# A change to a kernel

A Trainium2 kernel in raw Bass. Each change is traced through the code before it is run; then its result is given, and at the end why.

## The inputs

From the reference program:

~~~python
kernel_name = 'mk_prb_d1_jaxref_r8_f050e0'
~~~

The reference program's inputs, by name, type and shape:

~~~text
L0_attn_x: float32 [2, 1024, 128]
L0_attn_Wq: float32 [128, 128]
L0_attn_Wk: float32 [128, 128]
L0_attn_Wv: float32 [128, 128]
L0_attn_g_scale: float32 []
L0_ffn_g1: float32 [128]
L0_ffn_g2: float32 [128]
L0_ffn_wq: float32 [128, 128]
L0_ffn_wk: float32 [128, 32]
L0_ffn_wv: float32 [128, 32]
L0_ffn_wo: float32 [128, 128]
L0_ffn_gate: float32 [128, 4]
L0_ffn_w1: float32 [4, 128, 384]
L0_ffn_w2: float32 [4, 384, 128]
L0_ffn_w3: float32 [4, 128, 384]
~~~

## The kernel

This version passes the check below. Parts that the changes do not touch are left out, as marked.

~~~python
from contextlib import ExitStack
import concourse.bass as bass
from concourse import mybir
F32 = mybir.dt.float32
BF16 = mybir.dt.bfloat16
ALU = mybir.AluOpType
ACT = mybir.ActivationFunctionType
AX = mybir.AxisListType
ds = bass.ds
P = 128
BATCH, SEQ, DIM = 2, 1024, 128
TILES = BATCH * SEQ // P
SEQ_TILES = SEQ // P
CT = 4
CHUNKS = TILES // CT
CHUNK = CT * P
HEADS, KV_HEADS, HD = 16, 4, 8
GROUP = 4
GROUPS = HEADS // GROUP
ITERS = BATCH * GROUPS
PARTS = 4
HEAD_COLS = PARTS * HD
WINDOW = 3 * HD
TERMS = 3 * WINDOW
BIAS_ROW = 96
Q_WINDOWS, K_WINDOWS = (0, 0, HD), (0, HD, 0)
QK_HEADS = 2 * HEADS
ROPE_HEADS = HEADS + KV_HEADS
QK_COLS, ROPE_COLS, V_COLS = 2 * DIM, ROPE_HEADS * HD, DIM + KV_HEADS * HD
EXPERTS, HIDDEN = 4, 384
HT = HIDDEN // P
LN_EPS, RMS_EPS, NORM_EPS = 1e-5, 1.1920928955078125e-07, 1e-12
MASKED = -1e30
BIG = 3e38
BANK = 512
SLOT = 2 * BANK
COS_STEPS = [(j, h, 1) for j in range(SEQ_TILES) for h in range(GROUP)]
CAUSAL_STEPS = ([(j, h, 1) for j in range(4) for h in range(GROUP)]
                + [(j, h, 2) for j in (4, 5) for h in (0, 2)] + [(6, 0, 4), (7, 0, 4)])
STEPS = len(COS_STEPS) + len(CAUSAL_STEPS)
MAX_PIECES = [(t, p) for t in range(SEQ_TILES) for p in range(1 + t // 4)]
COS_JOBS = ([("out_causal", 0, 0), ("out_causal", 1, 0)]
            + [("max", h, n) for h in (0, 1) for n in range(len(MAX_PIECES))] + [("neg_max", 0, 0)]
            + [("max", h, n) for h in (2, 3) for n in range(len(MAX_PIECES))] + [("neg_max", 1, 0)])
CAUSAL_JOBS = [("cos", 0, 0), ("cos", 1, 0), ("out_cos", 0, 0), ("out_cos", 1, 0), ("key", 0, 0), ("query", 0, 0)]
MAX_STEPS = 26
COS_ISSUED = ([0, 0, 0, 1, 2] + [2 + -(-(len(COS_JOBS) - 3) * (i + 1) // MAX_STEPS) for i in range(MAX_STEPS)]
              + [len(COS_JOBS)])
CAUSAL_ISSUED = [1, 2, 2, 2, 2, 2, 3, 4, 5] + [6] * (len(CAUSAL_STEPS) - 9)
JOBS = len(COS_JOBS) + len(CAUSAL_JOBS)
FIRST_JOBS = 4
assert STEPS % 2 == 0 and JOBS % 2 == 0 and FIRST_JOBS % 2 == 0
TILE_CREDIT = 2 * SEQ_TILES
RES_CREDIT = 3
LAID = {"q_cos": 48 * GROUP, "k_cos": 48 * GROUP, "query0": 96, "query1": 96, "key": 48, "neg_max0": 16, "neg_max1": 16}
def build(nc, x, wq_cos, wk_cos, wv_cos, g_scale, g1, g2, wq, wk, wv, wo, gate, w1, w2, w3,
          cos_table, sin_table, out):
    ctx = ExitStack()
    with ctx:
        def sb(name, shape, dt=F32):
            return ctx.enter_context(nc.sbuf_tensor(name, shape, dt))
        def sem(name):
            return ctx.enter_context(nc.semaphore(name))
# ... lines 64 to 87 left out
        q_cos_t = sb("q_cos_t", [P, GROUP, SEQ], BF16)
        k_cos_t = sb("k_cos_t", [P, GROUP, SEQ], BF16)
        q_causal_t = sb("q_causal_t", [P, GROUP, SEQ], BF16)
        k_causal_t = sb("k_causal_t", [P, SEQ], BF16)
# ... lines 92 to 102 left out
        room = probs[:, :, :, :].rearrange("p a h s -> p (a h s)")
        def part(start, size):
            return room[:, start:start + size]
        xn_stage = part(0, CHUNK)
# ... lines 107 to 126 left out
        ps = ctx.enter_context(nc.psum_tensor("ps", [P, 8, BANK], F32))
        acc = ps[:, 4:6, :]
        aux = [ps[:, 6 + i, :] for i in range(2)]
        aux_b = [a.bitcast(BF16) for a in aux]
        def slot(n):
            return ps[:, 2 * (n % 2):2 * (n % 2) + 2, :].rearrange("p b n -> p (b n)")
        s_x = [sem(f"x_landed{i}") for i in range(CHUNKS)]
        s_wqkv, s_small, s_w_rest, s_rope_t = sem("wqkv_landed"), sem("small_landed"), sem("rest_landed"), sem("tables_landed")
        s_const, s_clear, s_rows = sem("constants_made"), sem("buffers_cleared"), sem("rows_cleared")
        s_wscaled = sem("weights_scaled")
        s_dve0, s_stats, s_root0 = sem("dve_steps_stats"), sem("stats_made"), sem("roots_made")
        s_xn, s_xn_saved = sem("xn_staged"), sem("xn_saved")
        s_xt_ps, s_xt, s_proj = sem("xt_in_psum"), sem("xt_ready"), sem("projected")
        s_sq, s_vc, s_nsq, s_nroot = sem("squares_ready"), sem("v_copied"), sem("norm_squares_ready"), sem("norms_ready")
        s_dve1, s_rin, s_rope = sem("dve_steps_proj"), sem("rope_input_ready"), sem("rope_steps")
        s_again = sem("high_parts_again")
        s_hi, s_mid, s_res, s_lo = sem("high_parts"), sem("middle_parts"), sem("residues"), sem("low_parts")
        s_sc, s_pr = sem("scores_ready"), sem("probs_ready")
        s_pv, s_accfree = sem("key_tiles_used"), sem("acc_copied")
# ... lines 146 to 152 left out
        block = ctx.enter_context(nc.Block())
        def step_view(n, j, heads, causal):
            s = slot(n)
            if not causal or j < 4:
                return s[:, (j * P if causal else 0):SEQ].unsqueeze(1)
            width = SEQ - j * P
            if heads == 2:
                return s.rearrange("p (h n) -> p h n", h=2)[:, :, 0:width]
            return s[:, 0:heads * width].rearrange("p (h n) -> p h n", h=heads)
        @block.sync
        def _(sp):
            for c in range(CHUNKS):
                b, t0 = divmod(c * CT, SEQ_TILES)
                src = x[b, t0 * P:(t0 + CT) * P, :].rearrange("(t p) d -> p t d", p=P)
                dst = x_tok[:, c * CHUNK:(c + 1) * CHUNK].rearrange("p (t d) -> p t d", t=CT)
                sp.dma_start(dst, src).then_inc(s_x[c], 16)
            sp.dma_start(w_1[:, :, :], w1.rearrange("e i h -> i e h")).then_inc(s_w_rest, 16)
            sp.dma_start(w_3[:, :, :], w3.rearrange("e i h -> i e h")).then_inc(s_w_rest, 16)
            sp.dma_start(w_2[:, :, :], w2.rearrange("e (h i) d -> i (e h) d", i=P)).then_inc(s_w_rest, 16)
            sp.dma_start(w_o[:, :], wo).then_inc(s_w_rest, 16)
            sp.dma_start(w_gate[:, :], gate).then_inc(s_w_rest, 16)
            def lay_out(signal, src, dst, windows, heads):
                for h in heads:
                    for w, row in enumerate(windows):
                        sp.dma_start(dst[w * WINDOW:(w + 1) * WINDOW, h, :],
                                     parts_t[src][h * HEAD_COLS + row:h * HEAD_COLS + row + WINDOW, :])\
                          .then_inc(s_laid[signal], 16)
            def lay_out_cos(base):
                sp.wait_ge(s_free, base + 3)
                lay_out("q_cos", "q_cos", q_cos_t, Q_WINDOWS, range(GROUP))
                sp.wait_ge(s_free, base + 4)
                lay_out("k_cos", "k_cos", k_cos_t, K_WINDOWS, range(GROUP))
            sp.wait_ge(s_rows, 4)
            lay_out_cos(0)
            with sp.Fori(0, ITERS) as it:
                base = it * JOBS + FIRST_JOBS
                sp.wait_ge(s_free, base + 2)
                sp.wait_ge(s_sc, it * STEPS + 1)
                lay_out("key", "key", k_causal_t[:, :].unsqueeze(1), K_WINDOWS, range(1))
                lay_out("query0", "query", q_causal_t, Q_WINDOWS, (0, 1))
                lay_out("query1", "query", q_causal_t, Q_WINDOWS, (2, 3))
                for a in range(2):
                    sp.wait_ge(s_free, base + (COS_JOBS.index(("neg_max", a, 0)) + 3))
                    sp.dma_start(q_causal_t[BIAS_ROW:BIAS_ROW + 1, 2 * a:2 * a + 2, :], neg_max_t[:, a, :])\
                      .then_inc(s_laid[f"neg_max{a}"], 16)
                lay_out_cos(base + len(COS_JOBS))
            for name in ("q_cos", "k_cos"):
                sp.wait_ge(s_laid[name], (ITERS + 2) * LAID[name])
            for c in range(CHUNKS):
                b, t0 = divmod(c * CT, SEQ_TILES)
                dst = out[b, t0 * P:(t0 + CT) * P, :].rearrange("(t p) d -> p t d", p=P)
                sp.wait_ge(s_f3["y_used"], (c + 1) * EXPERTS + 2)
                sp.dma_start(dst, x_tok[:, c * CHUNK:(c + 1) * CHUNK].rearrange("p (t d) -> p t d", t=CT))\
                  .then_inc(s_f3["stored"], 16)
            sp.wait_ge(s_f3["stored"], 16 * CHUNKS)
        @block.gpsimd
        def _(pool):
# ... lines 210 to 216 left out
                                   base=0, pattern=[[-1, P]], channel_multiplier=1).then_inc(s_const, 1)
            pool.affine_select(out=mask_q[:, :], in_=mask_q[:, :], compare_op=ALU.is_ge, fill=MASKED,
                               base=0, pattern=[[-1, P]], channel_multiplier=1).then_inc(s_const, 1)
            pool.affine_select(out=mask_k[:, :], in_=mask_k[:, :], compare_op=ALU.is_ge, fill=MASKED,
                               base=0, pattern=[[1, P]], channel_multiplier=-1).then_inc(s_const, 1)
            pool.memset(v_cos_pad[:, :, :, HD:], 0.0).then_inc(s_clear, 1)
            pool.memset(v_causal_pad[:, :, HD:], 0.0).then_inc(s_clear, 1)
            pool.memset(neg_piece[:, :, :, :], BIG).then_inc(s_clear, 1)
            pool.memset(out_t[:, 1, :], 1.0).then_inc(s_clear, 1)
            pool.wait_ge(s_clear, 6)
            pool.memset(v_cos_pad[:, :, :, HD:HD + 1], 1.0).then_inc(s_clear, 1)
            pool.memset(v_causal_pad[:, :, HD:HD + 1], 1.0).then_inc(s_clear, 1)
            pool.wait_ge(s_rope_t, 32)
            with pool.Fori(0, CHUNKS) as c:
                pool.wait_ge(s_xn, CT * c + CT)
                pool.tensor_copy(xn[:, ds(c * CHUNK, CHUNK)], xn_stage).then_inc(s_xn_saved, 1)
                pool.wait_ge(s_rin, c + 1)
                pool.wait_ge(s_lo, 2 * c + 1)
                heads = CT * ROPE_HEADS
                table = ds((c % 2) * CT * HD, CT * HD)
                cos_c = cos_t[:, table].rearrange("p (t d) -> p t d", t=CT)
                sin_c = sin_t[:, table].rearrange("p (t d) -> p t d", t=CT)
# ... lines 239 to 249 left out
                pool.tensor_tensor(rope_a, rope_a, rope_b, ALU.add).then_inc(s_rope, 1)
                for n, (flat, count) in enumerate(((parts_cos, CT * QK_HEADS), (parts_rope, CT * ROPE_HEADS))):
                    pool.wait_ge(s_hi, 2 * c + (n + 1))
                    words = flat[:, ds(c * (count * HEAD_COLS), count * HEAD_COLS)].bitcast(F32)\
                        .rearrange("p (h w) -> p h w", w=HEAD_COLS // 2)
                    pool.tensor_copy(words[:, :, 3 * HD // 2:], words[:, :, 0:HD // 2]).then_inc(s_again, 1)
            with pool.Fori(0, ITERS) as it:
                b, g = it // GROUPS, it % GROUPS
                pool.wait_ge(s_pv, it * (2 * SEQ_TILES) + (TILE_CREDIT - SEQ_TILES))
# ... lines 259 to 269 left out
            pool.wait_ge(s_free, 2 + FIRST_JOBS + ITERS * JOBS + 2)
            with pool.Fori(0, CHUNKS) as c:
                b, t0 = c // 2, (c % 2) * CT
                pool.wait_ge(s_f1["t_ps"], c + 1)
# ... lines 274 to 286 left out
        def _(act):
            for n, (dst, src) in enumerate((
                    (w_qk[:, 0:128], wq_cos), (w_qk[:, 128:256], wk_cos), (w_qk[:, 256:384], wq),
                    (w_qk[:, 384:416], wk), (w_v[:, 0:128], wv_cos), (w_v[:, 128:160], wv))):
                act.dma_start(dst, src).then_inc(s_wqkv, 16)
            act.dma_start(g1_col[:, :], g1).then_inc(s_small, 16)
            act.dma_start(g2_col[:, :], g2).then_inc(s_small, 16)
            act.dma_start(g_col[:, :], g_scale).then_inc(s_small, 16)
            act.dma_start(cos_t[:, :], cos_table).then_inc(s_rope_t, 16)
            act.dma_start(sin_t[:, :], sin_table).then_inc(s_rope_t, 16)
            act.wait_ge(s_stats, 1)
            act.activation(roots[:, :, :], roots[:, :, :], ACT.Sqrt).then_inc(s_root0, 1)
            with act.Fori(0, CHUNKS) as c:
                act.wait_ge(s_xt_ps, c + 1)
                act.wait_ge(s_proj, c + 1)
                act.activation(xn_t, ps[:, 6, :], ACT.Copy).then_inc(s_xt, 1)
                act.wait_ge(s_proj, c + 2)
                act.wait_ge(s_nsq, c + 1)
                act.activation(squares.rearrange("p (t n) -> p t n", t=CT), ps[:, 0:CT, 0:QK_COLS],
                               ACT.Square).then_inc(s_sq, 1)
                v_ps = ps[:, 4:6, 0:2 * V_COLS].rearrange("p b (t n) -> p b t n", t=2)
                act.activation(v_cos[:, ds(c * CHUNK, CHUNK)].rearrange("p (b t n) -> p b t n", b=2, t=2),
                               v_ps[:, :, :, 0:DIM], ACT.Copy).then_inc(s_vc, 1)
                act.wait_ge(s_nsq, c + 2)
                act.activation(norms, norms, ACT.Sqrt).then_inc(s_nroot, 1)
                a_parts = parts_cos[:, ds(c * (CT * QK_HEADS * HEAD_COLS), CT * QK_HEADS * HEAD_COLS)]\
                    .rearrange("p (h s d) -> p h s d", s=PARTS, d=HD)
                r_parts = parts_rope[:, ds(c * (CT * ROPE_HEADS * HEAD_COLS), CT * ROPE_HEADS * HEAD_COLS)]\
                    .rearrange("p (h s d) -> p h s d", s=PARTS, d=HD)
                unit_h = unit.rearrange("p (h d) -> p h d", d=HD)
                rope_h = rope_a.rearrange("p (h d) -> p h d", d=HD)
                act.wait_ge(s_res, 3 * c + (RES_CREDIT + 1))
                act.activation(a_parts[:, :, 0, :], unit_h, ACT.Copy).then_inc(s_hi, 1)
                act.wait_ge(s_rope, 4 * c + 4)
                act.activation(r_parts[:, :, 0, :], rope_h, ACT.Copy).then_inc(s_hi, 1)
                act.wait_ge(s_res, 3 * c + (RES_CREDIT + 2))
                act.activation(a_parts[:, :, 1, :], unit_h, ACT.Copy).then_inc(s_mid, 1)
                act.wait_ge(s_res, 3 * c + (RES_CREDIT + 3))
                act.activation(r_parts[:, :, 1, :], rope_h, ACT.Copy).then_inc(s_mid, 1)
            with act.Fori(0, ITERS) as it:
                for n, (j, h, heads) in enumerate(COS_STEPS + CAUSAL_STEPS):
                    causal = n >= len(COS_STEPS)
                    tile = j + SEQ_TILES * causal
                    if h == 0:
                        act.wait_ge(s_pv, it * (2 * SEQ_TILES) + (tile - 1 + TILE_CREDIT))
                    act.wait_ge(s_sc, it * STEPS + (n + 2))
                    first = j * P if causal else 0
                    act.activation(probs[:, j % 2, h:h + heads, first:SEQ], step_view(n, j, heads, causal),
                                   ACT.Exp).then_inc(s_pr, 1)
            with act.Fori(0, CHUNKS) as c:
                act.wait_ge(s_f1["t_ps"], c + 2)
                act.wait_ge(s_f1["wo"], c + 1)
# ... lines 339 to 343 left out
            act.activation(sum_sq[:, :], sum_sq[:, :], ACT.Sqrt).then_inc(s_f2["root"], 1)
            with act.Fori(0, CHUNKS) as c:
                act.wait_ge(s_f2["t_ps"], c + 1)
                act.wait_ge(s_f2["gate"], c + 1)
# ... lines 348 to 351 left out
            act.activation(g_exp[:, :, :], logits[:, :, :], ACT.Exp).then_inc(s_f2["exp"], 1)
            with act.Fori(0, CHUNKS) as c:
                for k in range(EXPERTS * HT):
                    act.wait_ge(s_f3["up"], c * (EXPERTS * HT) + (k + 1))
# ... lines 356 to 358 left out
        def _(dve):
            step0 = [0]
            def link(ins):
                step0[0] += 1
                ins.then_inc(s_dve0, 1)
                dve.wait_ge(s_dve0, step0[0])
            for s, n in ((s_proj, 1), (s_nsq, 1), (s_lo, 1), (s_res, RES_CREDIT), (s_sc, 1), (s_pr, 2), (s_pv, TILE_CREDIT),
                         (s_free, 2), (s_accfree, 1), (s_f1["t_ps"], 1), (s_f1["wo"], 1), (s_f1["x1"], 1),
                         (s_f1["ssq"], 1), (s_f2["gate"], 1), (s_f2["t"], 1), (s_f2["logits"], 1),
                         (s_f3["h"], 2), (s_f3["y"], 2), (s_f3["y_used"], 2)):
                dve.sem_inc(s, n)
            for name, n in LAID.items():
                dve.sem_inc(s_laid[name], n)
            for t in (q_cos_t, k_cos_t, q_causal_t):
                dve.memset(t[64:P, :, :], 0.0).then_inc(s_rows, 1)
            dve.memset(k_causal_t[64:P, :], 0.0).then_inc(s_rows, 1)
            dve.wait_ge(s_rows, 4)
            dve.memset(k_causal_t[BIAS_ROW:BIAS_ROW + 1, :], 1.0).then_inc(s_clear, 1)
            dve.memset(parts_rope[:, TILES * ROPE_HEADS * HEAD_COLS:], 0.0).then_inc(s_clear, 1)
            for t in range(TILES):
                dve.wait_ge(s_x[t // CT], 16)
                ins = dve.bn_stats(stat[:, t, :], x_tok[:, t * DIM:(t + 1) * DIM])
            link(ins)
            dve.tensor_tensor(s_mean[:, :], stat[:, :, 1], stat[:, :, 4], ALU.add).then_inc(s_dve0, 1)
            dve.tensor_tensor(s_diff[:, :], stat[:, :, 1], stat[:, :, 4], ALU.subtract).then_inc(s_dve0, 1)
            step0[0] += 2
            link(dve.tensor_tensor(s_var[:, :], stat[:, :, 2], stat[:, :, 5], ALU.add))
# ... lines 386 to 394 left out
            dve.wait_ge(s_wqkv, 96)
            dve.wait_ge(s_small, 48)
            dve.tensor_scalar(w_qk[:, 256:384], w_qk[:, 256:384], g1_col[:, :], float(HD) ** -0.5,
                              ALU.mult, ALU.mult).then_inc(s_wscaled, 1)
            dve.tensor_scalar(w_qk[:, 384:416], w_qk[:, 384:416], g1_col[:, :], None, ALU.mult).then_inc(s_wscaled, 1)
            dve.tensor_scalar(w_v[:, DIM:V_COLS], w_v[:, DIM:V_COLS], g1_col[:, :], None, ALU.mult)\
               .then_inc(s_wscaled, 1)
            dve.wait_ge(s_root0, 1)
            link(dve.reciprocal(scales[:, :, :], roots[:, :, :]))
            with dve.Fori(0, CHUNKS) as c:
                for t in range(CT):
                    dve.tensor_scalar(xn_stage[:, t * DIM:(t + 1) * DIM],
                                      x_tok[:, ds(c * CHUNK + t * DIM, DIM)],
                                      s_mean[:, ds(c * CT + t, 1)], scales[:, 0, ds(c * CT + t, 1)],
                                      ALU.subtract, ALU.mult).then_inc(s_xn, 1)
                r1 = scales[:, 1, ds(c * CT, CT)]
                dve.wait_ge(s_sq, c + 1)
                dve.tensor_reduce(norms, squares.rearrange("p (h d) -> p h d", d=HD), AX.X, ALU.add)\
                   .then_inc(s_nsq, 1)
                dve.tensor_tensor(rope_in.rearrange("p (t n) -> p t n", t=CT), ps[:, 0:CT, QK_COLS:QK_COLS + ROPE_COLS],
                                  r1.unsqueeze(2).to_broadcast([P, CT, ROPE_COLS]), ALU.mult).then_inc(s_rin, 1)
                v_ps = ps[:, 4:6, 0:2 * V_COLS].rearrange("p b (t n) -> p b t n", t=2)
                dve.wait_ge(s_vc, c + 1)
                dve.tensor_tensor(v_causal[:, ds(c * (CT * KV_HEADS * HD), CT * KV_HEADS * HD)]
                                  .rearrange("p (b t n) -> p b t n", b=2, t=2), v_ps[:, :, :, DIM:V_COLS],
# ... lines 420 to 424 left out
                dve.reciprocal(inv_norms, norms).then_inc(s_dve1, 1)
                dve.wait_ge(s_dve1, 4 * c + 3)
                inv_q = inv_norms.rearrange("p (t h) -> p t h", t=CT)[:, :, 0:HEADS]
                dve.tensor_scalar(inv_q, inv_q, g_col[:, :], None, ALU.mult).then_inc(s_dve1, 1)
                dve.wait_ge(s_dve1, 4 * c + 4)
                dve.tensor_tensor(unit.rearrange("p (t h d) -> p t h d", t=CT, d=HD),
                                  ps[:, 0:CT, 0:QK_COLS].rearrange("p t (h d) -> p t h d", d=HD),
                                  inv_norms.rearrange("p (t h) -> p t h", t=CT).unsqueeze(3)
                                  .to_broadcast([P, CT, QK_HEADS, HD]), ALU.mult).then_inc(s_res, 1)
                a_parts = parts_cos[:, ds(c * (CT * QK_HEADS * HEAD_COLS), CT * QK_HEADS * HEAD_COLS)]\
                    .rearrange("p (h s d) -> p h s d", s=PARTS, d=HD)
                r_parts = parts_rope[:, ds(c * (CT * ROPE_HEADS * HEAD_COLS), CT * ROPE_HEADS * HEAD_COLS)]\
                    .rearrange("p (h s d) -> p h s d", s=PARTS, d=HD)
                unit_h = unit.rearrange("p (h d) -> p h d", d=HD)
                rope_h = rope_a.rearrange("p (h d) -> p h d", d=HD)
                dve.wait_ge(s_hi, 2 * c + 1)
                dve.tensor_tensor(unit_h, unit_h, a_parts[:, :, 0, :], ALU.subtract).then_inc(s_res, 1)
                dve.wait_ge(s_hi, 2 * c + 2)
                dve.tensor_tensor(rope_h, rope_h, r_parts[:, :, 0, :], ALU.subtract).then_inc(s_res, 1)
                dve.wait_ge(s_mid, 2 * c + 1)
                dve.tensor_tensor(a_parts[:, :, 2, :], unit_h, a_parts[:, :, 1, :], ALU.subtract).then_inc(s_lo, 1)
                dve.wait_ge(s_mid, 2 * c + 2)
                dve.tensor_tensor(r_parts[:, :, 2, :], rope_h, r_parts[:, :, 1, :], ALU.subtract).then_inc(s_lo, 1)
                dve.wait_ge(s_lo, 2 * c + 3)
                dve.wait_ge(s_xn_saved, c + 1)
            def empty_slot(base, index, kind, a, b, it):
                k = index % 2
                dve.wait_ge(s_fill, base + (index + 1))
                if kind in ("cos", "query", "key"):
                    name = ("q_cos", "k_cos")[a] if kind == "cos" else kind
                    rows = HEAD_COLS if kind == "key" else P
                    for signal in ("query0", "query1") if kind == "query" else (name,):
                        dve.wait_ge(s_laid[signal], (it + 1) * LAID[signal])
                    dve.tensor_copy(parts_t[name][0:rows, :], aux_b[k][0:rows, :]).then_inc(s_free, 1)
                elif kind == "neg_max":
                    dve.wait_ge(s_laid[f"neg_max{a}"], (it + 1) * LAID[f"neg_max{a}"])
                    dve.tensor_copy(neg_max_t[:, a, :], aux_b[k][0:2 * SEQ_TILES, 0:P]).then_inc(s_free, 1)
                elif kind == "max":
                    t, piece = MAX_PIECES[b]
                    width = min((t + 1) * P - piece * BANK, BANK)
                    dve.tensor_reduce(neg_piece[:, a, t, piece:piece + 1], aux[k][:, 0:width], AX.X, ALU.max,
                                      negate=True).then_inc(s_free, 1)
            def normalise(base, index, step, dst):
                k = index % 2
                o = aux[k].rearrange("p (t h d) -> p t h d", t=CT, h=GROUP)
                dve.wait_ge(s_fill, base + (index + 1))
                dve.reciprocal(recip[:, k, :, :], o[:, :, :, HD]).then_inc(s_norm, 1)
                dve.wait_ge(s_norm, step)
                dve.tensor_tensor(dst.rearrange("p (t h d) -> p t h d", t=CT, h=GROUP), o[:, :, :, 0:HD],
                                  recip[:, k, :, :].unsqueeze(3).to_broadcast([P, CT, GROUP, HD]),
                                  ALU.mult).then_inc(s_free, 1)
            def copy_acc(which, tiles_done):
                dve.wait_ge(s_pv, tiles_done)
                dve.tensor_copy(out_t[:, which, :], acc.rearrange("p b n -> p (b n)")).then_inc(s_accfree, 1)
            cols, half_cols = SEQ_TILES * 32, CT * 32
            for n, (kind, a) in enumerate((("cos", 0), ("cos", 1), ("key", 0), ("query", 0))):
                empty_slot(0, n, kind, a, 0, 0)
            with dve.Fori(0, ITERS) as it:
                base = it * JOBS
                tiles = it * (2 * SEQ_TILES)
                for n, (kind, a, b) in enumerate(COS_JOBS):
                    if kind == "out_causal":
                        normalise(base, FIRST_JOBS + n, it * 4 + (a + 1),
                                  att_causal[:, ds(it * cols + a * half_cols, half_cols)])
                    else:
                        empty_slot(base, FIRST_JOBS + n, kind, a, b, it)
                    if kind == "max" and b == len(MAX_PIECES) - 1:
                        dve.wait_ge(s_free, base + (FIRST_JOBS + n + 1 + 2))
                        dve.tensor_tensor(neg_max[:, a, :], neg_piece[:, a, :, 0], neg_piece[:, a, :, 1],
                                          ALU.min).then_inc(s_negmax, 1)
                for n, (kind, a, b) in enumerate(CAUSAL_JOBS):
                    if n == 2:
                        copy_acc(0, tiles + (SEQ_TILES + TILE_CREDIT))
# ... lines 498 to 501 left out
                    else:
                        empty_slot(base, index, kind, a, b, it + 1)
                copy_acc(1, tiles + (2 * SEQ_TILES + TILE_CREDIT))
            for a in range(2):
                normalise(ITERS * JOBS, FIRST_JOBS + a, ITERS * 4 + (a + 1),
                          att_causal[:, ITERS * cols + a * half_cols:ITERS * cols + (a + 1) * half_cols])
            with dve.Fori(0, CHUNKS) as c:
                chunk = ds(c * CHUNK, CHUNK)
                dve.wait_ge(s_f1["wo"], c + 2)
# ... lines 511 to 515 left out
                dve.tensor_reduce(sum_sq[:, ds(c * CT, CT)], f_stage.rearrange("p (t d) -> p t d", t=CT),
                                  AX.X, ALU.add).then_inc(s_f1["ssq"], 1)
            dve.wait_ge(s_f1["ssq"], CHUNKS + 1)
            dve.tensor_scalar(sum_sq[:, :], sum_sq[:, :], 1.0 / DIM, RMS_EPS, ALU.mult, ALU.add)\
               .then_inc(s_f2["ms"], 1)
            dve.wait_ge(s_f2["root"], 1)
            dve.reciprocal(s_var[:, :], sum_sq[:, :]).then_inc(s_f2["r2"], 1)
            dve.wait_ge(s_f2["r2"], 1)
            with dve.Fori(0, CHUNKS) as c:
                dve.wait_ge(s_f2["gate"], c + 1)
                dve.tensor_tensor(f_stage.rearrange("p (t d) -> p t d", t=CT),
# ... lines 527 to 530 left out
                dve.tensor_copy(logits[:, ds(c * CT, CT), :],
                                ps[:, 1, 0:CT * EXPERTS].rearrange("p (t e) -> p t e", t=CT)).then_inc(s_f2["logits"], 1)
            dve.wait_ge(s_f2["logits"], CHUNKS + 1)
            steps2 = [0]
            def link2(ins):
                steps2[0] += 1
                ins.then_inc(s_f2["dve"], 1)
                dve.wait_ge(s_f2["dve"], steps2[0])
# ... lines 539 to 544 left out
            pairs = [(i, j) for i in range(EXPERTS) for j in range(i + 1, EXPERTS)]
            for n, (i, j) in enumerate(pairs):
                ins = dve.tensor_tensor(g_cmp[:, n, :], g_exp[:, :, i], g_exp[:, :, j], ALU.is_ge)
            link2(ins)
            for n, (i, j) in enumerate(pairs):
                link2(dve.tensor_tensor(g_rank[:, :, j], g_rank[:, :, j], g_cmp[:, n, :], ALU.add))
                link2(dve.tensor_tensor(g_rank[:, :, i], g_rank[:, :, i], g_cmp[:, n, :], ALU.subtract))
# ... lines 552 to 557 left out
            link2(dve.tensor_tensor(comb[:, :].rearrange("p (t e) -> p t e", t=TILES), g_exp[:, :, :],
                                    g_max.unsqueeze(2).to_broadcast([P, TILES, EXPERTS]), ALU.mult))
            dve.wait_ge(s_f1["y"], CHUNKS)
            with dve.Fori(0, CHUNKS) as c:
                def add_expert(e):
                    dve.wait_ge(s_f3["y"], c * EXPERTS + (e + 3))
                    if e:
                        dve.wait_ge(s_f3["y_used"], c * EXPERTS + (e + 2))
                    for t in range(CT):
                        acc_t = x_tok[:, ds(c * CHUNK + t * DIM, DIM)]
                        ins = dve.scalar_tensor_tensor(
                            out=acc_t, in0=ps[:, 4 + e % 2, t * DIM:(t + 1) * DIM],
                            scalar=comb[:, ds(c * (CT * EXPERTS) + (t * EXPERTS + e), 1)], in1=acc_t,
                            op0=ALU.mult, op1=ALU.add)
                    ins.then_inc(s_f3["y_used"], 1)
# ... lines 573 to 578 left out
                        dve.tensor_tensor(hidden[e % 2][:, h, :], gated[k % 2], ps[:, 2 + k % 2, :], ALU.mult)\
                           .then_inc(s_f3["h"], 1)
                    if e:
                        add_expert(e - 1)
                add_expert(EXPERTS - 1)
        @block.tensor
        def _(pe):
            pe.wait_ge(s_const, 8)
            pe.wait_ge(s_wscaled, 3)
            with pe.Fori(0, CHUNKS) as c:
                pe.wait_ge(s_xn, CT * c + CT)
                for t in range(CT):
                    ins = pe.transpose(ps[:, 6, t * P:(t + 1) * P], xn_stage[:, t * DIM:(t + 1) * DIM], ident[:, :])
                ins.then_inc(s_xt_ps, 1)
                pe.wait_ge(s_xt, c + 1)
                pe.wait_ge(s_res, 3 * c + (RES_CREDIT - 2))
                for t in range(CT):
                    pe.matmul(ps[:, t, 0:QK_COLS + ROPE_COLS], xn_t[:, t * P:(t + 1) * P], w_qk[:, :],
                              start=True, stop=True)
                for t in range(CT):
                    v_out = ps[:, 4 + t // 2, (t % 2) * V_COLS:(t % 2 + 1) * V_COLS]
                    ins = pe.matmul(v_out, xn_t[:, t * P:(t + 1) * P], w_v[:, :], start=True, stop=True)
                ins.then_inc(s_proj, 1)
            pe.wait_ge(s_clear, 8)
            pe.wait_ge(s_again, 2 * CHUNKS)
            pe.wait_ge(s_lo, 2 * CHUNKS + 1)
            def aux_job(base, index, kind, a, b, batch, group):
                k = index % 2
                pe.wait_ge(s_free, base + (index + 1))
                if kind in ("cos", "query", "key"):
                    if kind == "cos":
                        flat, heads, first, step = parts_cos, QK_HEADS, a * HEADS, GROUP
                    elif kind == "query":
                        flat, heads, first, step = parts_rope, ROPE_HEADS, 0, GROUP
                    else:
                        flat, heads, first, step = parts_rope, ROPE_HEADS, HEADS, 1
                    for t in range(SEQ_TILES):
                        src = flat[:, ds(batch * (SEQ_TILES * heads * HEAD_COLS) + group * (step * HEAD_COLS)
                                         + (t * heads + first) * HEAD_COLS, P)]
                        ins = pe.transpose(aux_b[k][:, t * P:(t + 1) * P], src, ident_b[:, :])
                elif kind == "neg_max":
                    ins = pe.transpose(aux_b[k][0:2 * SEQ_TILES, 0:P],
                                       neg_max[:, 2 * a:2 * a + 2, :].rearrange("p h t -> p (h t)"), ident_b[:, :])
                elif kind == "max":
                    t, piece = MAX_PIECES[b]
                    width = min((t + 1) * P - piece * BANK, BANK)
                    last = piece == t // 4
                    ins = pe.matmul(aux[k][:, 0:width], q_causal_t[0:BIAS_ROW, a, t * P:(t + 1) * P],
                                    k_causal_t[0:BIAS_ROW, piece * BANK:piece * BANK + width], start=True, stop=True)
                    if last:
                        ins = pe.matmul(aux[k][:, width - P:width], ident_b[:, :], mask_q[:, :], start=False, stop=True,
                                        skip_group_check=True)
                else:
                    which = int(kind == "out_causal")
                    for t in range(CT):
                        lo = (a * CT + t) * P
                        ins = pe.transpose(aux[k][:, t * P:(t + 1) * P], out_t[:, which, lo:lo + P], ident[:, :])
                ins.then_inc(s_fill, 1)
            def scores(n, j, h, heads, causal):
                s = slot(n)
                for i in range(heads):
                    if causal:
                        width = SEQ - j * P
                        keys, queries = k_causal_t[:, j * P:(j + 1) * P], q_causal_t[:, h + i, :]
                        place = j * P if heads == 1 else (i * BANK if heads == 2 else i * width)
                    else:
                        width, place = SEQ, 0
                        keys, queries = k_cos_t[:, h, j * P:(j + 1) * P], q_cos_t[:, h, :]
                    done = 0
                    while done < width:
                        at = place + done
                        n_cols = min(width - done, BANK - at % BANK)
                        q0 = SEQ - width + done
                        first = at % BANK == 0 or i == 0 or heads == 2
                        ins = pe.matmul(s[:, at:at + n_cols], keys, queries[:, q0:q0 + n_cols], start=first,
                                        stop=True, skip_group_check=True)
                        if causal and done == 0:
                            ins = pe.matmul(s[:, at:at + P], ident_b[:, :], mask_k[:, :], start=False, stop=True,
                                            skip_group_check=True)
                        done += n_cols
                ins.then_inc(s_sc, 1)
            def values(j, quarter, causal):
                lo, hi = max(quarter * 256, j * P if causal else 0), (quarter + 1) * 256
                bank, at = divmod(lo, BANK)
                for h in range(GROUP):
                    v = v_causal_pad[:, j, :] if causal else v_cos_pad[:, j, h, :]
                    ins = pe.matmul(acc[32 * h:32 * h + 32, bank, at:at + hi - lo], v, probs[:, j % 2, h, lo:hi],
                                    start=(j == 0 and at == 0), stop=True, skip_group_check=True)
                return ins
            def score_step(n, it_first, exps, cos_laid):
                causal = len(COS_STEPS) <= n < STEPS
                j, h, heads = (COS_STEPS + CAUSAL_STEPS)[n % STEPS]
                if j == h == 0 and not causal:
                    pe.wait_ge(s_laid["q_cos"], it_first * LAID["q_cos"] + cos_laid * LAID["q_cos"])
                    pe.wait_ge(s_laid["k_cos"], it_first * LAID["k_cos"] + cos_laid * LAID["k_cos"])
                if j == 0 and causal and h in (0, 2):
                    name = f"neg_max{h // 2}"
                    pe.wait_ge(s_laid[name], it_first * LAID[name] + 2 * LAID[name])
                pe.wait_ge(s_pr, exps)
                scores(n, j, h, heads, causal)
            for n, (kind, a) in enumerate((("cos", 0), ("cos", 1), ("key", 0), ("query", 0))):
                aux_job(0, n, kind, a, 0, 0, 0)
            for n in range(2):
                score_step(n, 0, n + 1, 2)
            with pe.Fori(0, ITERS) as it:
                batch, group = it // GROUPS, it % GROUPS
                next_batch, next_group = ((it + 1) % ITERS) // GROUPS, ((it + 1) % ITERS) % GROUPS
                base = it * JOBS
                def next_job(n):
                    kind, a, b = (COS_JOBS + CAUSAL_JOBS)[n]
                    if kind == "out_causal":
# ... lines 690 to 692 left out
                    elif kind == "max" and b == 0 and a % 2 == 0:
                        if a == 0:
                            pe.wait_ge(s_laid["key"], (it + 2) * LAID["key"])
                        pe.wait_ge(s_laid[f"query{a // 2}"], (it + 2) * LAID[f"query{a // 2}"])
                    elif kind == "neg_max":
                        pe.wait_ge(s_negmax, it * GROUP + (2 * a + 2))
                    of_next = kind in ("cos", "key", "query")
                    aux_job(base, FIRST_JOBS + n, kind, a, b,
                            next_batch if of_next else batch, next_group if of_next else group)
                def value_quarter(j, quarter, causal, steps_done):
                    first = quarter == (j // 2 if causal else 0)
                    if first:
                        pe.wait_ge(s_pr, it * STEPS + (steps_done + 2))
                    if first and j == 0:
                        pe.wait_ge(s_vb if causal else s_va, it + 1)
                        pe.wait_ge(s_accfree, it * 2 + (1 + causal))
                    ins = values(j, quarter, causal)
                    if quarter == 3:
                        ins.then_inc(s_pv, 1)
                plan = COS_ISSUED + [len(COS_JOBS) + i for i in CAUSAL_ISSUED] + [JOBS, JOBS]
                tile_of = [step[0] + SEQ_TILES * (n >= len(COS_STEPS)) for n, step in enumerate(COS_STEPS + CAUSAL_STEPS)]
                tile_of += [2 * SEQ_TILES] * 2
                pending, issued = [], 0
# ... lines 716 to 731 left out
            for a in range(2):
                aux_job(ITERS * JOBS, FIRST_JOBS + a, "out_causal", a, 0, 0, 0)
            pe.wait_ge(s_w_rest, 80)
            with pe.Fori(0, CHUNKS) as c:
                pe.wait_ge(s_f1["staged"], c + 1)
                for t in range(CT):
# ... lines 738 to 741 left out
                for t in range(CT):
                    ins = pe.matmul(ps[:, 1, t * DIM:(t + 1) * DIM], att_stage_t[:, t * P:(t + 1) * P], w_o[:, :],
                                    start=True, stop=True)
                ins.then_inc(s_f1["wo"], 1)
            with pe.Fori(0, CHUNKS) as c:
                pe.wait_ge(s_f2["xs"], c + 1)
                pe.wait_ge(s_f2["t"], c + 1)
# ... lines 749 to 753 left out
                for t in range(CT):
                    ins = pe.matmul(ps[:, 1, t * EXPERTS:(t + 1) * EXPERTS], f_stage_t[:, t * P:(t + 1) * P],
                                    w_gate[:, :], start=True, stop=True)
                ins.then_inc(s_f2["gate"], 1)
            pe.wait_ge(s_f2["t"], CHUNKS + 1)
            pe.wait_ge(s_f2["logits"], CHUNKS + 1)
            with pe.Fori(0, CHUNKS) as c:
                def down(e):
                    pe.wait_ge(s_f3["h"], c * (EXPERTS * HT) + ((e + 1) * HT + 2))
                    pe.wait_ge(s_f3["y_used"], c * EXPERTS + (e + 1))
                    for t in range(CT):
                        for h in range(HT):
                            ins = pe.matmul(ps[:, 4 + e % 2, t * DIM:(t + 1) * DIM],
                                            hidden[e % 2][:, h, t * P:(t + 1) * P], w_2[:, e * HT + h, :],
                                            start=h == 0, stop=h == HT - 1)
                    ins.then_inc(s_f3["y"], 1)
# ... lines 770 to 780 left out
def kernel(**inputs):
# ... lines 782 to 788 left out
    sign = _np.where(_np.arange(HD) < HD // 2, -1.0, 1.0)
    def tiled(table):
        table = table.astype(_np.float32).reshape(SEQ_TILES, P, HD)
        return _np.ascontiguousarray(table.transpose(1, 0, 2).reshape(P, SEQ_TILES * HD))
# ... lines 793 to 803 left out
    for name, a in arrays.items():
        feeds[f"in_{name}"] = _np.ascontiguousarray(a)
        aps[name] = nc.dram_tensor(f"in_{name}", a.shape, _mybir.dt.float32, kind="ExternalInput").ap()
    result = nc.dram_tensor("out_dram", (BATCH, SEQ, DIM), _mybir.dt.float32, kind="ExternalOutput").ap()
# ... lines 808 to 810 left out
~~~

## The check

Each version is built for the chip and then run in the instruction-level simulator with its race detector on. The run must end, and the outputs must be finite and agree with the reference within bounds. A version can fail by a data race, a semaphore race, a deadlock, NaN or inf, wrong values, a read of memory that it has not written, or a refusal by the build. The simulator fills memory that was never written with NaN and refuses most reads of bytes that still belong to an earlier tile. The race detector takes semaphore waits and drains, with what follows from them, as order. Queue order serves between TensorE's matmuls and transposes, except in the row-tile case below; on another engine it does not order a compute instruction's write after an earlier compute instruction's read, whatever the distance. It also counts as data races, when nothing orders them, two engines on one PSUM bank and 32-partition quadrant, reads included; two matmuls from different row tiles of one tiling mode into one bank and quadrant; and two Pool instructions in which different Q7 cores both read or both write the same 16 partitions, the cores being counted from each operand's start partition. A wait on an engine's compute instruction covers its earlier compute instructions. Most reads of SBUF or PSUM bytes last written under another tensor's name are refused, padding included.

## Change 1, to the kernel above

~~~diff
--- before.py
+++ after.py
@@ -223,9 +223,16 @@
             pool.memset(v_causal_pad[:, :, HD:], 0.0).then_inc(s_clear, 1)
             pool.memset(neg_piece[:, :, :, :], BIG).then_inc(s_clear, 1)
             pool.memset(out_t[:, 1, :], 1.0).then_inc(s_clear, 1)
-            pool.wait_ge(s_clear, 6)
+            pool.wait_ge(s_clear, 5)
             pool.memset(v_cos_pad[:, :, :, HD:HD + 1], 1.0).then_inc(s_clear, 1)
             pool.memset(v_causal_pad[:, :, HD:HD + 1], 1.0).then_inc(s_clear, 1)
+            pool.wait_ge(s_clear, 7)
+            for n, t in enumerate((q_cos_t, k_cos_t, q_causal_t)):
+                pool.memset(t[64:P, :, :], 0.0).then_inc(s_rows, 1)
+                pool.wait_ge(s_rows, n + 1)
+            pool.memset(k_causal_t[64:P, :], 0.0).then_inc(s_rows, 1)
+            pool.wait_ge(s_rows, 4)
+            pool.memset(k_causal_t[BIAS_ROW:BIAS_ROW + 1, :], 1.0).then_inc(s_clear, 1)
             pool.wait_ge(s_rope_t, 32)
             with pool.Fori(0, CHUNKS) as c:
                 pool.wait_ge(s_xn, CT * c + CT)
@@ -296,10 +303,11 @@
             act.dma_start(sin_t[:, :], sin_table).then_inc(s_rope_t, 16)
             act.wait_ge(s_stats, 1)
             act.activation(roots[:, :, :], roots[:, :, :], ACT.Sqrt).then_inc(s_root0, 1)
-            with act.Fori(0, CHUNKS) as c:
+            def copy_xt(c):
                 act.wait_ge(s_xt_ps, c + 1)
                 act.wait_ge(s_proj, c + 1)
                 act.activation(xn_t, ps[:, 6, :], ACT.Copy).then_inc(s_xt, 1)
+            def project_chunk(c, more):
                 act.wait_ge(s_proj, c + 2)
                 act.wait_ge(s_nsq, c + 1)
                 act.activation(squares.rearrange("p (t n) -> p t n", t=CT), ps[:, 0:CT, 0:QK_COLS],
@@ -317,12 +325,18 @@
                 rope_h = rope_a.rearrange("p (h d) -> p h d", d=HD)
                 act.wait_ge(s_res, 3 * c + (RES_CREDIT + 1))
                 act.activation(a_parts[:, :, 0, :], unit_h, ACT.Copy).then_inc(s_hi, 1)
+                if more:
+                    copy_xt(c + 1)
                 act.wait_ge(s_rope, 4 * c + 4)
                 act.activation(r_parts[:, :, 0, :], rope_h, ACT.Copy).then_inc(s_hi, 1)
                 act.wait_ge(s_res, 3 * c + (RES_CREDIT + 2))
                 act.activation(a_parts[:, :, 1, :], unit_h, ACT.Copy).then_inc(s_mid, 1)
                 act.wait_ge(s_res, 3 * c + (RES_CREDIT + 3))
                 act.activation(r_parts[:, :, 1, :], rope_h, ACT.Copy).then_inc(s_mid, 1)
+            copy_xt(0)
+            with act.Fori(0, CHUNKS - 1) as c:
+                project_chunk(c, more=True)
+            project_chunk(CHUNKS - 1, more=False)
             with act.Fori(0, ITERS) as it:
                 for n, (j, h, heads) in enumerate(COS_STEPS + CAUSAL_STEPS):
                     causal = n >= len(COS_STEPS)
@@ -369,11 +383,6 @@
                 dve.sem_inc(s, n)
             for name, n in LAID.items():
                 dve.sem_inc(s_laid[name], n)
-            for t in (q_cos_t, k_cos_t, q_causal_t):
-                dve.memset(t[64:P, :, :], 0.0).then_inc(s_rows, 1)
-            dve.memset(k_causal_t[64:P, :], 0.0).then_inc(s_rows, 1)
-            dve.wait_ge(s_rows, 4)
-            dve.memset(k_causal_t[BIAS_ROW:BIAS_ROW + 1, :], 1.0).then_inc(s_clear, 1)
             dve.memset(parts_rope[:, TILES * ROPE_HEADS * HEAD_COLS:], 0.0).then_inc(s_clear, 1)
             for t in range(TILES):
                 dve.wait_ge(s_x[t // CT], 16)
@@ -401,12 +410,13 @@
                .then_inc(s_wscaled, 1)
             dve.wait_ge(s_root0, 1)
             link(dve.reciprocal(scales[:, :, :], roots[:, :, :]))
-            with dve.Fori(0, CHUNKS) as c:
+            def stage_xn(c):
                 for t in range(CT):
                     dve.tensor_scalar(xn_stage[:, t * DIM:(t + 1) * DIM],
                                       x_tok[:, ds(c * CHUNK + t * DIM, DIM)],
                                       s_mean[:, ds(c * CT + t, 1)], scales[:, 0, ds(c * CT + t, 1)],
                                       ALU.subtract, ALU.mult).then_inc(s_xn, 1)
+            def project_chunk(c, more):
                 r1 = scales[:, 1, ds(c * CT, CT)]
                 dve.wait_ge(s_sq, c + 1)
                 dve.tensor_reduce(norms, squares.rearrange("p (h d) -> p h d", d=HD), AX.X, ALU.add)\
@@ -431,6 +441,10 @@
                                   ps[:, 0:CT, 0:QK_COLS].rearrange("p t (h d) -> p t h d", d=HD),
                                   inv_norms.rearrange("p (t h) -> p t h", t=CT).unsqueeze(3)
                                   .to_broadcast([P, CT, QK_HEADS, HD]), ALU.mult).then_inc(s_res, 1)
+                if more:
+                    dve.wait_ge(s_xn_saved, c + 1)
+                    dve.wait_ge(s_xt_ps, c + 1)
+                    stage_xn(c + 1)
                 a_parts = parts_cos[:, ds(c * (CT * QK_HEADS * HEAD_COLS), CT * QK_HEADS * HEAD_COLS)]\
                     .rearrange("p (h s d) -> p h s d", s=PARTS, d=HD)
                 r_parts = parts_rope[:, ds(c * (CT * ROPE_HEADS * HEAD_COLS), CT * ROPE_HEADS * HEAD_COLS)]\
@@ -446,7 +460,6 @@
                 dve.wait_ge(s_mid, 2 * c + 2)
                 dve.tensor_tensor(r_parts[:, :, 2, :], rope_h, r_parts[:, :, 1, :], ALU.subtract).then_inc(s_lo, 1)
                 dve.wait_ge(s_lo, 2 * c + 3)
-                dve.wait_ge(s_xn_saved, c + 1)
             def empty_slot(base, index, kind, a, b, it):
                 k = index % 2
                 dve.wait_ge(s_fill, base + (index + 1))
@@ -477,8 +490,14 @@
                 dve.wait_ge(s_pv, tiles_done)
                 dve.tensor_copy(out_t[:, which, :], acc.rearrange("p b n -> p (b n)")).then_inc(s_accfree, 1)
             cols, half_cols = SEQ_TILES * 32, CT * 32
-            for n, (kind, a) in enumerate((("cos", 0), ("cos", 1), ("key", 0), ("query", 0))):
-                empty_slot(0, n, kind, a, 0, 0)
+            stage_xn(0)
+            with dve.Fori(0, CHUNKS - 1) as c:
+                project_chunk(c, more=True)
+            for n in range(2):
+                empty_slot(0, n, "cos", n, 0, 0)
+            project_chunk(CHUNKS - 1, more=False)
+            empty_slot(0, 2, "key", 0, 0, 0)
+            empty_slot(0, 3, "query", 0, 0, 0)
             with dve.Fori(0, ITERS) as it:
                 base = it * JOBS
                 tiles = it * (2 * SEQ_TILES)
@@ -585,11 +604,12 @@
         def _(pe):
             pe.wait_ge(s_const, 8)
             pe.wait_ge(s_wscaled, 3)
-            with pe.Fori(0, CHUNKS) as c:
+            def transpose_xn(c):
                 pe.wait_ge(s_xn, CT * c + CT)
                 for t in range(CT):
                     ins = pe.transpose(ps[:, 6, t * P:(t + 1) * P], xn_stage[:, t * DIM:(t + 1) * DIM], ident[:, :])
                 ins.then_inc(s_xt_ps, 1)
+            def project_chunk(c):
                 pe.wait_ge(s_xt, c + 1)
                 pe.wait_ge(s_res, 3 * c + (RES_CREDIT - 2))
                 for t in range(CT):
@@ -599,9 +619,6 @@
                     v_out = ps[:, 4 + t // 2, (t % 2) * V_COLS:(t % 2 + 1) * V_COLS]
                     ins = pe.matmul(v_out, xn_t[:, t * P:(t + 1) * P], w_v[:, :], start=True, stop=True)
                 ins.then_inc(s_proj, 1)
-            pe.wait_ge(s_clear, 8)
-            pe.wait_ge(s_again, 2 * CHUNKS)
-            pe.wait_ge(s_lo, 2 * CHUNKS + 1)
             def aux_job(base, index, kind, a, b, batch, group):
                 k = index % 2
                 pe.wait_ge(s_free, base + (index + 1))
@@ -676,8 +693,21 @@
                     pe.wait_ge(s_laid[name], it_first * LAID[name] + 2 * LAID[name])
                 pe.wait_ge(s_pr, exps)
                 scores(n, j, h, heads, causal)
-            for n, (kind, a) in enumerate((("cos", 0), ("cos", 1), ("key", 0), ("query", 0))):
-                aux_job(0, n, kind, a, 0, 0, 0)
+            transpose_xn(0)
+            with pe.Fori(0, CHUNKS - 1) as c:
+                project_chunk(c)
+                transpose_xn(c + 1)
+            pe.wait_ge(s_again, 2 * 2)
+            pe.wait_ge(s_lo, 2 * 2 + 1)
+            pe.wait_ge(s_xt, CHUNKS)
+            for n in range(2):
+                aux_job(0, n, "cos", n, 0, 0, 0)
+            project_chunk(CHUNKS - 1)
+            pe.wait_ge(s_clear, 8)
+            pe.wait_ge(s_again, 2 * CHUNKS)
+            pe.wait_ge(s_lo, 2 * CHUNKS + 1)
+            aux_job(0, 2, "key", 0, 0, 0, 0)
+            aux_job(0, 3, "query", 0, 0, 0, 0)
             for n in range(2):
                 score_step(n, 0, n + 1, 2)
             with pe.Fori(0, ITERS) as it:
~~~

### Trace

1. The diff, hunk by hunk.
- Pool: the `s_clear` wait goes 6 to 5, a new wait is added at 7, and the clears of `q_cos_t`, `k_cos_t`, `q_causal_t`, `k_causal_t` rows 64:128 and the bias-row memset move here (`s_rows`, `s_clear`).
- ACT: `copy_xt(c + 1)` (bank 6 to `xn_t`; `s_xt_ps`, `s_proj`, `s_xt`) moves into chunk c, and the last chunk is peeled.
- DVE: the row clears are removed. `stage_xn(c + 1)` moves into chunk c behind `s_xn_saved` and `s_xt_ps`, and the trailing `s_xn_saved` wait is removed. `empty_slot` jobs 0 and 1 come before the last chunk.
- PE: `transpose_xn(c + 1)` follows `project_chunk(c)`. Aux jobs 0 and 1 (banks 6 and 7) come before chunk 3, behind `s_again`, `s_lo`, `s_xt`.

2. `s_clear` counts. Before the change, six increments preceded Pool's wait: four Pool memsets and two from DVE. Now DVE gives one (the `parts_rope` tail), so five exist before `pool.wait_ge(s_clear, 5)`, and the value 5 needs all of them. The two ones-memsets bring it to 7, which is the full count at `wait_ge(s_clear, 7)`. The bias row makes 8, matching PE's `wait_ge(s_clear, 8)`. Every wait is at the total reachable at that point, so no two sets of increments can meet it.

3. Pool against Pool. The Trainium skill (GPSIMD Engine Reference) states that consecutive Pool instructions are no barrier between cores. Do two unordered writes to the same 16 partitions come from different cores?
- The first clear starts at partition 64, so partitions 64-79 belong to core 0, against core 4 in the full-tile memsets. `wait_ge(s_clear, 7)` orders it after both ones-memsets, and through them after the earlier Pool instructions.
- The clears are chained by `s_rows` at 1, 2, 3, 4. The bias memset at partition 96 follows the wait at 4.
- After the bias memset come `wait_ge(s_rope_t, 32)`, `wait_ge(s_xn, 4)` and `pool.tensor_copy(xn[:, ds(c * CHUNK, CHUNK)], xn_stage)`.
- The bias memset writes partition 96. Counted from its start partition, that is core 0. The copy writes all 128 partitions from 0, so partitions 96-111 are written by core 6.
- Both instructions write, with different cores, in the same 16 partitions. The check counts this pair as a race unless a wait orders them.

4. Is there a wait between them? Pool has no `wait_ge(s_clear, 8)`.
- `s_rope_t` comes from ACT's DMAs at the start, and these follow no Pool instruction.
- `s_xn` >= 4 comes from DVE's `stage_xn(0)`. The printed DVE waits before it are `s_x`, `s_dve0`, `s_wqkv`, `s_small` and `s_root0`. `s_root0` follows ACT's wait on `s_stats`, which comes from DVE. None descends from the eighth `s_clear` increment.
- The only wait on 8 is PE's, now placed after `project_chunk(CHUNKS - 1)`, far later.
- Lines 386-394 (DVE statistics) are left out. The diff leaves them unchanged, and in the passing version Pool had no such memset for them to wait on.
- The `s_rows` wait at 4 covers the four clears but not the bias memset, which comes after it.

The pair is unordered on every schedule. This is a data race under the Pool core rule, met in chunk 0 of the projection phase.

5. SP and the bias row. `sp.wait_ge(s_rows, 4)` still has four increments to wait for. `lay_out` writes rows 0..72 (3 × `WINDOW` = 72), which overlaps the clears in rows 64-72, and the wait orders that. The key layout stays below row 96. PE's full-partition reads of `k_causal_t` come after `s_clear` 8. This closes.

6. `xn_stage` and `xn_t`.
- `stage_xn(c + 1)` waits `s_xn_saved` >= c+1 (Pool's copy of chunk c) and `s_xt_ps` >= c+1 (PE's transposes of chunk c), so both readers are done.
- `copy_xt(c + 1)` waits `s_proj` >= c+2. With the credit of 1, that means projection c has finished reading `xn_t`.
- `transpose_xn(c + 1)` rewrites bank 6 after PE's `wait_ge(s_xt, c + 1)` in `project_chunk(c)`, so ACT's read of the bank is complete.

7. Liveness, c = 0.
- PE: `s_xn` 4, transpose, `s_xt` 1, `s_res` >= 1 (credit 3), projection, then a wait for `s_xn` 8.
- DVE: squares, the `unit` multiply (`s_res` 4), `s_xn_saved` 1, stage (`s_xn` 8).
- ACT: high part at `s_res` 4, then `copy_xt(1)` with `s_xt_ps` 2 available.
- Pool's rope work needs `s_rin` 1 and `s_lo` 1.
- PE's `project_chunk(1)` needs `s_res` >= 4. The `unit` multiply is DVE's last read of banks 0-5, so they are free.

Trips c = 1 and c = 2 shift by 1, 2, 3 and 4 in the same way, with no cycle.

8. The peeled end.
- After `transpose_xn(3)`, PE waits `s_again` 4, `s_lo` 5 (chunks 0 and 1, which is batch 0's eight tiles) and `s_xt` 4.
- `s_xt` 4 comes from `copy_xt(3)` in ACT's chunk 2, which needs `s_xt_ps` 4 and `s_proj` 4. Both are reached.
- Job 0 then writes bank 6 after ACT's read. Job 1 writes bank 7, with `s_free` credit 2 meeting both waits.
- DVE finishes chunk 2 without needing projection 3, empties slots 0 and 1 at `s_fill` 1 and 2, then waits `s_sq` 4.
- The cos reads end at (7·32+16)·32+128 = 7808 <= 8192, inside batch 0, so chunks 2 and 3 are not touched.
- Jobs 2 and 3 wait `s_free` 3 and 4, after DVE's reads of banks 6 and 7.

9. Aliasing with `room`. The `parts_t` buffers are now written while `xn_stage`, `squares`, `unit` and others are live for chunk 3, and SP's `lay_out_cos(0)` reads them early. Their allocation is in left-out lines 64-87, 92-102 and 107-126, so an overlap cannot be settled from the printed lines. The body of `next_job` is also partly left out and is unchanged.

10. The removed trailing wait on `s_xn_saved`. For chunk 3, Pool's copy out of `xn_stage` (inside `probs`) must precede ACT's first Exp into `probs`. PE waits `s_again` 8, which is a later Pool instruction and so covers the copy, and ACT waits `s_sc` from PE. This is ordered.

11. Weighing. The semaphore counts are exact and no cycle appears. The PSUM banks and the staging buffers are each ordered by a quoted wait. One fault is certain by the printed lines: the bias-row memset on Pool (core 0, partition 96) and the following `tensor_copy` into `xn` (core 6, partitions 96-111) have no wait between them. The possible aliasing in step 9 would come later and is not shown. The forecast is a data race reported at the first Pool copy.

Verdict before the run: it fails with a data race (chance of passing: 17 in 100).

### Result

The version failed with a data race.

~~~text
RaceCondition: Serialization hazard (Pool instruction with Q7 core 0 writing SBUF partitions 96-111 then Pool instruction with Q7 core 6 writing SBUF partitions 96-111): the earlier instruction is Pool instruction #24 and engine Pool is only synchronized with Pool instructions through #23 when the current instruction issues; two Q7 cores both reading, or both writing, the same 16 SBUF partitions at the same time can corrupt data and hang the Pool engine (seen on trn2 hardware). Make the Pool engine wait for the earlier instruction's completion before it issues the current one.
Earlier instruction:
I-204 :  PL Memset wait:S[rows_cleared]>=4 out=[dt.bfloat16@k_causal_t_set+98304:[[1024, 1], [1, 1024]]] mode=Const constant=16256  update:S[buffers_cleared]++1
Current instruction:
I-216 :  PL TensorCopy out=[dt.float32@xn_set:R[Pool_tmp_221][[2048, 128], [1, 512]]] in=[dt.float32@probs_set:[[8192, 128], [1, 512]]]  update:S[xn_saved]++1
~~~

## Trying a fix

Steps 3 and 4 found this fault: I-204 is the memset of `k_causal_t` row 96 (core 0), I-216 the copy from `xn_stage` into `xn` (core 6 on partitions 96-111). Order covers only through #23, not #24. Pool must wait for the eighth `s_clear` increment.

~~~diff
--- before.py
+++ after.py
@@ -234,4 +234,5 @@
             pool.wait_ge(s_rows, 4)
             pool.memset(k_causal_t[BIAS_ROW:BIAS_ROW + 1, :], 1.0).then_inc(s_clear, 1)
+            pool.wait_ge(s_clear, 8)
             pool.wait_ge(s_rope_t, 32)
             with pool.Fori(0, CHUNKS) as c:
~~~

The wait needs all eight increments: seven were already required at `wait_ge(s_clear, 7)`, and the eighth is the bias memset's own. It therefore orders that memset before the copy and cannot deadlock. No storage is added. The remaining risk is a fault that the early stop hid, most likely an overlap of staging buffers in the left-out allocation lines, now that chunk 3 overlaps jobs 0 and 1. The printed order otherwise holds, so passing is more likely. Chance of passing: 76 in 100.

The patched version passed the check.

The run confirms that one wait is enough for the check; the patched version was not run on a chip. The patch cures the fault: all eight increments include the bias memset's. It takes back no part of the change and gives up only the overlap of that memset with the copy. The forecast's overlap of staging buffers was a guess at left-out lines, and no such fault was reported.

## Why change 1 failed

The rule comes from the check: two Pool instructions in which different Q7 cores both read or both write the same 16 partitions need a wait or an explicit drain between them, even on different tensors, because the cores are counted from each operand's start partition. In the kernel before the change the bias memset ran on DVE, and the copy stood behind Pool memsets that start at partition 0 and so have its core mapping.

On a chip. The message reports corruption and hangs on trn2. The Trainium skill (GPSIMD Engine Reference) states that consecutive Pool instructions are no barrier between cores. This kernel was not run on a chip.

The trace in hindsight. Steps 3 and 4 decided the verdict, and they hold. Step 5 names one row too many: 72 rows are rows 0-71, so the overlap with the clears is rows 64-71, which leaves its conclusion as it was. Step 4 set aside left-out DVE lines by argument; the message confirms that nothing ordered the memset before the copy.

Step 9 left an overlap between `parts_t` and `room` open on left-out lines. The patched version adds one wait and keeps the early jobs, so the check found no fault there. Its pass also agrees with the conclusions of steps 5 to 8 and 10.

To carry over. When an instruction moves onto Pool, compare the core mapping of each of its operands with those of the earlier and later Pool instructions that no wait orders against it. Where different cores both read or both write the same 16 partitions, Pool needs a wait or an explicit drain that covers the earlier instruction before it issues the later one. A wait may be on the earlier instruction's own increment or on one that follows from its completion.
